# A change to a kernel

A Trainium2 kernel in raw Bass. Each change is traced through the code before it is run; then its result is given, and at the end why.

## The inputs

The reference program's inputs, by name, type and shape:

~~~text
x: float32 [3125, 128]
src: int32 [103125]
dst: int32 [103125]
edge_attr_64: float32 [103125, 64]
L0_gnn_W1: float32 [128, 128]
L0_gnn_b1: float32 [128]
L0_gnn_W2: float32 [128, 128]
L0_gnn_b2: float32 [128]
L1_gnn_W: float32 [128, 128]
L1_gnn_att: float32 [4, 32]
L2_gnn_gamma: float32 [128]
L2_gnn_beta: float32 [128]
L2_gnn_Wl: float32 [128, 256]
L2_gnn_bl: float32 [256]
L2_gnn_Wr: float32 [128, 256]
L2_gnn_br: float32 [256]
L2_gnn_att: float32 [2, 128]
L2_gnn_res_W: float32 [128, 128]
L2_gnn_bias: float32 [128]
L3_gnn_k2f_W: float32 [64, 128]
L3_gnn_Wi: float32 [128, 128]
L3_gnn_bi: float32 [128]
L3_gnn_Wj: float32 [128, 128]
L3_gnn_bj: float32 [128]
L3_gnn_res_int_W1: float32 [3, 128, 128]
L3_gnn_res_int_b1: float32 [3, 128]
L3_gnn_res_int_W2: float32 [3, 128, 128]
L3_gnn_res_int_b2: float32 [3, 128]
L3_gnn_dense_W: float32 [128, 128]
L3_gnn_dense_b: float32 [128]
L3_gnn_u: float32 [128]
L3_gnn_res_at_W1: float32 [2, 128, 128]
L3_gnn_res_at_b1: float32 [2, 128]
L3_gnn_res_at_W2: float32 [2, 128, 128]
L3_gnn_res_at_b2: float32 [2, 128]
~~~

## The kernel

This version passes the check below. Parts that the changes do not touch are left out, as marked.

~~~python
import math
from contextlib import ExitStack
import numpy as np
import concourse.bass as bass
from concourse import mybir
ALU = mybir.AluOpType
ACT = mybir.ActivationFunctionType
AX = mybir.AxisListType
F32 = mybir.dt.float32
I32 = mybir.dt.int32
BF16 = mybir.dt.bfloat16
FP16 = mybir.dt.float16
P = 128
F = 128
WIN = 20
PARTS = 3
# ... lines 17 to 20 left out
SENT = SUB - 1
RING = 4
DEEP = 6
# ... lines 24 to 27 left out
NEAR = 2.0 ** 97
CHUNK = 512
BANKS = 8
GROUP = 24
# ... lines 32 to 39 left out
def ceil_div(a, b):
    return -(-a // b)
# ... lines 42 to 45 left out
def over_tiles(eng, tiles, stages, head=1, ring=RING):
# ... lines 47 to 61 left out
def wait_count(eng, sem, count):
    if not isinstance(count, int) or count > 0:
        eng.wait_ge(sem, count)
# ... lines 65 to 69 left out
        self.tiles = ins["src_flat"].shape[0]
# ... lines 71 to 75 left out
        self.heads, self.stride, self.cells = heads, stride, heads * stride
# ... lines 77 to 87 left out
    def sem(self, name):
        s = self.ctx.enter_context(self.nc.semaphore(f"{self.name}_{name}"))
        self.sems.append(s)
        return s
# ... lines 92 to 118 left out
def load_everything(k):
    nc, ins = k.nc, k.ins
    B, T, N = k.blocks, k.tiles, k.n_nodes
    k.bank = [k.ctx.enter_context(nc.psum_tensor(f"bank{i}", [P, CHUNK], F32)) for i in range(BANKS)]
# ... lines 123 to 126 left out
    k.acc = k.sb("acc", [P, 2, N])
# ... lines 128 to 149 left out
    k.small = k.sb("small", [P, 16])
# ... lines 151 to 154 left out
    k.rows = k.wide[:, :, :].rearrange("p a n -> p (a n)")[:, 0:T * WIN]
# ... lines 156 to 214 left out
    k.sums = [nc.dram_tensor(f"sums{j}", [N + P, F], F32).ap() for j in range(SENT)]
# ... lines 216 to 220 left out
    matrices, rows, columns = (k.sb(name, [P, ins[name].shape[1]]) for name in ("matrices", "rows", "columns"))
# ... lines 222 to 225 left out
        for name, width in names:
# ... lines 227 to 342 left out
def place_windows(k):
    nc, T = k.nc, k.tiles
    with Stage(k, "windows") as st:
        placed, local = st.sem("placed"), st.sem("local")
        with st.block() as block:
            @block.vector
            def _(dve):
                dve.tensor_scalar(k.base[:, :], k.first[:, :], k.win_off[:, 0:1], None, ALU.add).then_inc(placed, 1)
                dve.wait_ge(placed, 1)
                dve.tensor_tensor(k.local[:, :].rearrange("p (t j) -> p t j", j=SUB),
                                  k.dst_f[:, :].rearrange("p (t j) -> p t j", j=SUB),
                                  k.base[:, :].unsqueeze(2).to_broadcast([P, T, SUB]),
                                  ALU.subtract).then_inc(local, 1)
# ... lines 356 to 367 left out
class Locals:
    def __init__(self, st):
        self.placed, self.local, self.limited = st.sem("placed"), st.sem("local"), st.sem("limited")
        self.turned, self.copied, self.stored = st.sem("local_turned"), st.sem("local_copied"), st.sem("local_stored")
def place(k, dve, lo):
    dve.tensor_scalar(k.base[:, :], k.first[:, :], k.win_off[:, 0:1], None, ALU.add).then_inc(lo.placed, 1)
    dve.wait_ge(lo.placed, 1)
    dve.tensor_tensor(k.local[:, :].rearrange("p (t j) -> p t j", j=SUB),
                      k.dst_f[:, :].rearrange("p (t j) -> p t j", j=SUB),
                      k.base[:, :].unsqueeze(2).to_broadcast([P, k.tiles, SUB]), ALU.subtract).then_inc(lo.local, 1)
# ... lines 378 to 388 left out
def store_locals(k, sp, lo):
    flat = k.local_rows.rearrange("t (j e) -> (t j) e", e=P)
    for b, at, n in local_blocks(k):
        sp.wait_ge(lo.copied, b + 1)
        sp.dma_start(flat[at:at + n, :], local_copies(k)[0:n, at:at + P]).then_inc(lo.stored, 16)
    sp.wait_ge(lo.stored, 16 * len(local_blocks(k)))
def choose_passes(k, n_edges):
# ... lines 396 to 398 left out
    with Stage(k, "choice") as st:
        counted, summed, step = st.sem("counted"), st.sem("summed"), st.sem("step")
        with st.block() as block:
            @block.vector
            def _(dve):
                dve.tensor_reduce(k.small[:, 0:1], k.member[:, :], AX.X, ALU.add).then_inc(counted, 1)
# ... lines 405 to 410 left out
                dve.tensor_scalar(k.rebuild_i[:, :], k.small[:, 1:2], float(1 - k.tiles), float(k.tiles),
                                  ALU.mult, ALU.add)
                dve.tensor_scalar(k.win_step[:, :], k.small[:, 1:2], float(-WIN), float(WIN), ALU.mult, ALU.add)
                dve.tensor_scalar(k.first[:, :], k.first[:, :], k.small[:, 1:2], None, ALU.mult)
            @block.tensor
            def _(pe):
                pe.wait_ge(counted, 1)
                pe.matmul(k.bank[0][:, 0:1], k.ones[:, :], k.small[:, 0:1], start=True,
# ... lines 419 to 431 left out
class Rows:
    def __init__(self, weight, bias, table, parts):
        self.weight, self.bias, self.table, self.parts = weight, bias, table, parts
        self.width = weight.shape[1]
def project(k, name, src, jobs, clears=(), residual=None, late=(), fetch=()):
    J, cs = len(jobs), chunks(k.n_nodes)
    width = jobs[0].width
    per = CHUNK // width
    units = [(lo, min(lo + per, k.blocks)) for lo in range(0, k.blocks, per)]
    U, S = len(units), RING
    split = J - 1
# ... lines 443 to 446 left out
    def columns(u):
        return (units[u][1] - units[u][0]) * width
    def rows(u, i):
        n = columns(u)
        kept = held[:, u * CHUNK:u * CHUNK + n] if jobs[i].table is not None else flat(u % S)[:, 0:n]
        return kept.rearrange("p (b f) -> p b f", f=width)
    def rest(u):
        return flat(u % S)[:, CHUNK:CHUNK + columns(u)].rearrange("p (b f) -> p b f", f=width)
    def piece(u):
        size = PARTS * CHUNK
        return pieces[:, (u % S) * size:(u % S) * size + PARTS * columns(u)].rearrange("p (b c f) -> p b c f",
                                                                                      c=PARTS, f=width)
    def bank(n):
        return k.bank[n % BANKS]
    with Stage(k, name) as st:
        ready, taken, cut1, cut2 = st.sem("ready"), st.sem("taken"), st.sem("cut1"), st.sem("cut2")
# ... lines 463 to 468 stand in the diff
            def _(pe):
                for u, (lo, hi) in enumerate(units):
                    for i, job in enumerate(jobs):
                        n = u * J + i
                        wait_count(pe, taken, n + 1 - BANKS)
                        for b in range(lo, hi):
                            mm = pe.matmul(bank(n)[:, (b - lo) * width:(b - lo + 1) * width],
                                           src[:, b * P:(b + 1) * P], job.weight, start=True, stop=True)
                        mm.then_inc(ready, 1)
                if residual is not None:
                    pe.wait_ge(taken, U * J)
                    for c, (lo, hi) in enumerate(cs):
                        pe.matmul(k.bank[c][:, 0:hi - lo], residual[0], src[:, lo:hi], start=True,
# ... lines 482 to 508 stand in the diff
                    if n < U:
                        act.wait_ge(taken, n * J + split + 1)
                        wait_count(act, stored[n % S], 16 * (n // S))
                        act.copy(piece(n)[:, :, 0, :], rows(n, split)).then_inc(rounded[0], 1)
                    if 0 <= n - 1 < U:
                        act.wait_ge(cut1, n)
                        act.copy(piece(n - 1)[:, :, 1, :], rest(n - 1)).then_inc(rounded[1], 1)
                    if n - 2 >= 0:
                        act.wait_ge(cut2, n - 1)
                        act.copy(piece(n - 2)[:, :, 2, :], rest(n - 2)).then_inc(rounded[2], 1)
                if residual is not None:
                    for c, (lo, hi) in enumerate(cs):
                        act.wait_ge(residual_ready, c + 1)
                        act.activation(residual[2][:, lo:hi], k.bank[c][:, 0:hi - lo], ACT.Identity,
# ... lines 523 to 539 stand in the diff
                    lo, hi = units[u]
                    for i, job in enumerate(jobs):
                        if job.table is not None:
                            sp.wait_ge(taken, u * J + i + 1)
                            sp.dma_start(job.table[lo * P:hi * P, :].rearrange("(b p) f -> p b f", p=P),
                                         rows(u, i)).then_inc(kept, 16)
                def store_pieces(u):
                    lo, hi = units[u]
                    sp.wait_ge(rounded[2], u + 1)
                    sp.dma_start(jobs[split].parts[lo * P:hi * P, :, :].rearrange("(b p) c f -> p b c f", p=P),
                                 piece(u)).then_inc(stored[u % S], 16)
                for to, held_in in fetch:
                    sp.dma_start(to, held_in).then_inc(fetched, 16)
                for n in range(U + 3):
                    if n < U:
# ... lines 555 to 557 left out
                wait_count(sp, kept, 16 * U * sum(job.table is not None for job in jobs))
                wait_count(sp, fetched, 16 * len(fetch))
                for i in range(S):
                    sp.wait_ge(stored[i], 16 * ceil_div(U - i, S))
def split_rows(k, name, rows, rest, parts, late=(), clears=()):
    width = rows.shape[1] // k.blocks
    groups = [(b, min(b + 5, k.blocks)) for b in range(0, k.blocks, 5)]
    G = len(groups)
    def cut(a, g):
        return a[:, groups[g][0] * width:groups[g][1] * width]
    with Stage(k, name) as st:
        rounded, left = ([st.sem(f"rounded{c}") for c in range(PARTS)],
                         [st.sem(f"left{c}") for c in range(PARTS - 1)])
        with st.block() as block:
            @block.scalar
            def _(act):
                for g in range(G):
                    act.copy(cut(parts[0], g), cut(rows, g)).then_inc(rounded[0], 1)
                for c in range(1, PARTS):
                    for g in range(G):
                        act.wait_ge(left[c - 1], g + 1)
                        act.copy(cut(parts[c], g), cut(rest, g)).then_inc(rounded[c], 1)
            @block.vector
            def _(dve):
                for c in range(PARTS - 1):
                    for g in range(G):
                        dve.wait_ge(rounded[c], g + 1)
                        if c > 0:
                            dve.wait_ge(left[c - 1], g + 1)
                        dve.tensor_tensor(cut(rest, g), cut(rows if c == 0 else rest, g), cut(parts[c], g),
                                          ALU.subtract).then_inc(left[c], 1)
            @block.sync
            def _(sp):
                for table, zeros, zeroed in clears:
                    sp.dma_start(table, zeros).then_inc(zeroed, 16)
                for landed, count in late:
                    sp.wait_ge(landed, count)
        st.sems.extend(landed for landed, count in late)
def normalise(k, name, src, dst, relu=False, weigh=None, turned=None, func=None, scale=1.0, bias=0.0, total=None):
    B, cs = k.blocks, chunks(k.n_nodes)
# ... lines 598 to 607 left out
    with Stage(k, name) as st:
# ... lines 609 to 612 left out
        turned_ready, taken, totalled = st.sem("turned_ready"), st.sem("taken"), st.sem("totalled")
        with st.block() as block:
            @block.vector
            def _(dve):
# ... lines 617 to 626 left out
                dve.tensor_tensor(apart, half_stats[:, :, 1], half_stats[:, :, 4], ALU.subtract).then_inc(step, 1)
# ... lines 628 to 658 left out
            def _(act):
                act.preload_act_table_set("sqrt_and_others")
                act.wait_ge(varied, 1)
                act.activation(root, var, ACT.Sqrt, bias=k.eps[:, 0:1], scale=1.0 / F).then_inc(rooted, 1)
                act.wait_ge(offset_ready, 1)
                for g in by_scalar:
                    at = span(g)
                    for b in range(at.start, at.stop):
                        a = act.activation(dst[:, b, :], src[:, b, :], ACT.Relu if relu else ACT.Identity,
                                           bias=offset[:, b:b + 1], scale=inverse[:, b:b + 1])
                    a.then_inc(act_normed, 1)
                if turned is not None:
                    for g, (lo, hi) in enumerate(cs):
                        act.wait_ge(turned_ready, g + 1)
                        if func is None:
                            act.copy(turned[:, lo:hi], k.bank[g][:, 0:hi - lo]).then_inc(taken, 1)
# ... lines 675 to 713 left out
def gather_sems(st, ring=RING):
# ... lines 715 to 718 left out
def repeated(k, one_pass, rows=False):
# ... lines 720 to 725 left out
def count_degrees(k):
# ... lines 727 to 747 left out
    def one_pass():
        with Stage(k, "deg") as st:
            placed, local_ready, same_ready = st.sem("placed"), st.sem("local_ready"), st.sem("same_ready")
            turned, taken, numbered, step = st.sem("turned"), st.sem("taken"), st.sem("numbered"), st.sem("step")
            group_tallied, copied = st.sem("group_tallied"), st.sem("copied")
            low_ready, high_ready, added = st.sem("low_ready"), st.sem("high_ready"), st.sem("added")
            with st.block() as block:
# ... lines 755 to 835 left out
                def _(act):
                    act.wait_ge(turned, 1)
                    for i, (at, n) in enumerate(halves):
                        last = act.copy(base_of[0:n, i:i + 1], based[0:n, i:i + 1])
# ... lines 840 to 875 left out
def over_groups(eng, tiles, lags, body):
    full, rest = tiles // GROUP, tiles % GROUP
# ... lines 878 to 972 left out
def build_counts(k, parts):
    def one_pass():
        count_cells(k)
        with Stage(k, "build") as st:
            hot_ready, counted, evicted = st.sem("hot_ready"), st.sem("counted"), st.sem("evicted")
            summed, kept, adds_begun, added = st.sem("summed"), st.sem("kept"), st.sem("adds_begun"), st.sem("added")
            stored = [st.sem(f"stored{i}") for i in range(2)]
# ... lines 980 to 1066 left out
        hot_ready, counted, evicted, stored, free = (st.sem("hot_ready"), st.sem("counted"), st.sem("evicted"),
                                                     st.sem("stored"), st.sem("free"))
# ... lines 1069 to 1093 left out
def sum_counted(k, parts):
    def one_pass():
        count_cells(k)
        rebuild_counts(k)
        with Stage(k, "counted") as st:
            loaded = [st.sem(f"loaded{i}") for i in range(2)]
            summed, kept, adds_begun, added = st.sem("summed"), st.sem("kept"), st.sem("adds_begun"), st.sem("added")
            with st.block() as block:
# ... lines 1102 to 1112 left out
                def _(pe):
                    def sums(now):
# ... lines 1115 to 1138 left out
def load_pair(k, sp, table, ends, pairs, windows, dst_loaded, win_loaded, pair):
    width = table.shape[2]
# ... lines 1141 to 1147 left out
def load_window(k, sp, table, at, dst_loaded, win_loaded, t):
    width = table.shape[2]
# ... lines 1150 to 1156 left out
def scatter_filtered(k, table):
    attr = k.ins["attr_rows"]
    last = SENT
    full = k.out.shape[0] // CHUNK
    tail = k.out.shape[0] - full * CHUNK
    joint, rows_bank = k.bank[full], k.bank[full + 1]
    m = k.acc[:, 0, :]
    def one_pass():
        load_sources(k)
        with Stage(k, "filt") as st:
# ... lines 1167 to 1188 left out
            with st.block() as block:
# ... lines 1190 to 1207 left out
                def _(pe):
                    def rows(t):
                        pe.wait_ge(onehot_t_ready, t.t + 1)
                        pe.wait_ge(win_loaded[t.slot], (t.rounds + 1) * 16)
                        wait_count(pe, msg_ready, t.t)
                        pe.sem_inc(products_begun, 1)
                        for j in range(SUB):
                            mm = pe.matmul(rows_bank[:, j * F:(j + 1) * F],
                                           k.onehot_t[t.two][:, j * P:(j + 1) * P],
                                           k.window[t.slot][:, 0:F], start=True, stop=True)
                        mm.then_inc(rows_ready, 1)
# ... lines 1219 to 1257 left out
                def _(act):
# ... lines 1259 to 1262 left out
                    def split(t):
# ... lines 1264 to 1356 left out
    repeated(k, one_pass, rows=True)
class Part:
# ... lines 1359 to 1361 left out
    def piece(self, i):
        lo = i * BATCH
        return lo, min(lo + BATCH, self.size)
    def columns(self, table):
        return table[:, bass.ds(self.first, self.size)]
class RunningMerge:
    STEPS = 9
    def __init__(self, k, st):
        self.k, self.a, self.heads, self.cells = k, k.soft1, HEADS1, k.soft1.cells
        self.planes = k.partial[:, :].rearrange("p (z t n) -> p z t n", z=2, n=WIN)
        self.new, self.change = k.best[0:1, 0:HEADS1], k.best[0:1, HEADS1:2 * HEADS1]
        self.step, self.raised, self.scaled = st.sem("m_step"), st.sem("m_raised"), st.sem("m_scaled")
        self.rescaled, self.added = st.sem("m_rescaled"), st.sem("m_added")
        self.tail_ready = st.sem("m_tail_ready")
# ... lines 1376 to 1390 left out
    def spread_piece(self, pe, part, i, bank):
        pe.wait_ge(self.step, self.at(part, 9))
        lo, hi = part.piece(i)
        pe.matmul(bank[:, 320:320 + (hi - lo) * WIN], self.a.own[:, :], self.k.factor_cells[:, lo * WIN:hi * WIN],
                  start=True, stop=True)
        return pe.matmul(bank[0:self.heads, 400:400 + (hi - lo) * WIN],
                         self.a.own[:, :].rearrange("p (h c) -> p h c", h=self.heads)[:, :, 0],
                         self.k.sum_cells[:, lo * WIN:hi * WIN], start=True, stop=True)
# ... lines 1399 to 1404 left out
    def find_change(self, dve, part):
# ... lines 1406 to 1409 left out
        dve.tensor_tensor(self.change, self.new, k.running[:, :], ALU.subtract).then_inc(self.step, 1)
        dve.wait_ge(self.step, self.at(part, 4))
        dve.tensor_copy(k.running[:, :], self.new).then_inc(self.step, 1)
    def take_best(self, dve, bank):
        k, cells, heads = self.k, self.cells, self.heads
        best, change = bank[:, 320:320 + heads], bank[:, 320 + heads:320 + 2 * heads]
        dve.tensor_tensor(k.small[0:cells, 4:4 + heads], best[0:cells, :],
                          self.a.own[:, :].rearrange("p (h c) -> p h c", h=heads)[:, :, 0], ALU.mult)
        dve.tensor_tensor(k.small[:, 8:8 + heads], change, k.head_mask[:, :], ALU.mult)
        dve.tensor_tensor(k.small[0:heads, 12:12 + heads], change[0:heads, :], k.ident[0:heads, 0:heads],
                          ALU.mult).then_inc(self.step, 1)
    def sum_best(self, dve, part):
        k, cells, heads = self.k, self.cells, self.heads
        dve.wait_ge(self.step, self.at(part, 6))
        dve.tensor_reduce(k.small[0:cells, 0:1], k.small[0:cells, 4:4 + heads], AX.X, ALU.add)
        dve.tensor_reduce(k.small[:, 1:2], k.small[:, 8:8 + heads], AX.X, ALU.add)
        dve.tensor_reduce(k.small[0:heads, 2:3], k.small[0:heads, 12:12 + heads], AX.X,
                          ALU.add).then_inc(self.step, 1)
    def spread_columns(self, dve, part):
        k, cells, n = self.k, self.cells, part.size
        dve.wait_ge(self.raised, part.g + 1)
        sums, factors = part.columns(k.weight_sum[0:cells, :]), part.columns(k.factor)
        place = self.a.place[:, :].unsqueeze(1).to_broadcast([cells, n, WIN])
        dve.tensor_tensor(sums, sums, factors, ALU.mult).then_inc(self.step, 1)
        dve.tensor_tensor(k.factor_cells[:, 0:n * WIN].rearrange("p (t n) -> p t n", n=WIN),
                          factors.unsqueeze(2).to_broadcast([cells, n, WIN]), place, ALU.mult)
        dve.wait_ge(self.step, self.at(part, 8))
        dve.tensor_tensor(k.sum_cells[:, 0:n * WIN].rearrange("p (t n) -> p t n", n=WIN),
                          sums.unsqueeze(2).to_broadcast([cells, n, WIN]), place, ALU.mult).then_inc(self.step, 1)
    def scale_piece(self, dve, part, i, bank):
        lo, hi = part.piece(i)
        tiles = bass.ds(part.first + lo, hi - lo)
        p = self.planes[:, 0, tiles, :].rearrange("p t n -> p (t n)")
        dve.tensor_tensor(p, p, bank[:, 320:320 + (hi - lo) * WIN], ALU.mult)
        dve.tensor_copy(self.planes[0:self.heads, 1, tiles, :].rearrange("p t n -> p (t n)"),
                        bank[0:self.heads, 400:400 + (hi - lo) * WIN]).then_inc(self.scaled, 1)
    def add_tiles(self, dve, part, lo, hi):
        k = self.k
        for i, at in zip(range(lo, hi), window_bases(k, dve, part.first + lo, hi - lo)):
            wait_count(dve, self.added, part.first + i)
            w = k.acc[:, :, bass.ds(at, WIN)]
            dve.tensor_tensor(w, w, self.planes[:, :, bass.ds(part.first + i, 1), :].rearrange("p z t n -> p z (t n)"),
                              ALU.add).then_inc(self.added, 1)
    def raise_change(self, act, part):
        k, cells, heads = self.k, self.cells, self.heads
        act.wait_ge(self.step, self.at(part, 7))
        act.activation(part.columns(k.factor), part.columns(k.neg_top[0:cells, :]), ACT.Exp,
                       bias=k.small[0:cells, 0:1], scale=-1.0)
        act.activation(k.small[:, 1:2], k.small[:, 1:2], ACT.Exp)
        act.activation(k.small[0:heads, 2:3], k.small[0:heads, 2:3], ACT.Exp).then_inc(self.raised, 1)
    def rescale(self, act, part, i):
        k, half = self.k, self.k.n_nodes // 2
        act.wait_ge(self.raised, part.g + 1)
        wait_count(act, self.added, part.first)
        lo = i % 2 * half
        lanes, factor = (slice(0, P), k.small[:, 1:2]) if i < 2 else (slice(0, self.heads), k.small[0:self.heads, 2:3])
        sums = k.acc[lanes, i // 2, lo:lo + half]
        act.mul(sums, sums, factor).then_inc(self.rescaled, 1)
    def beside_turn(self, pe, t, bank):
# ... lines 1469 to 1475 left out
        elif t.slot >= 9:
            self.spread_piece(pe, part, t.slot - 9, bank)
    def read_turn(self, dve, t, bank):
# ... lines 1479 to 1483 left out
        elif t.slot == 4:
            self.take_best(dve, bank)
        elif t.slot >= 9:
            self.scale_piece(dve, part, t.slot - 9, bank)
    def behind_turn(self, dve, t):
        part, past = self.of(t, 1), self.of(t, 2)
        if past is not None and t.slot < 4:
            if t.slot == 0:
                dve.wait_ge(self.scaled, 3 * past.g + 3)
                dve.wait_ge(self.rescaled, 4 * past.g + 4)
            self.add_tiles(dve, past, t.slot * ADDS, t.slot * ADDS + ADDS)
# ... lines 1495 to 1500 left out
        elif t.slot == 4:
            self.sum_best(dve, part)
        elif t.slot == 7:
            self.spread_columns(dve, part)
    def beside_keeping(self, act, t):
        part = self.of(t, 1)
        if part is None:
            return
        if t.slot == 4:
            self.raise_change(act, part)
        elif 5 <= t.slot < 9:
            self.rescale(act, part, t.slot - 5)
    def tail(self):
# ... lines 1514 to 1525 stand in the diff
        self.spread_best(pe, last, banks[1]).then_inc(self.tail_ready, 1)
        self.spread_piece(pe, last, 0, banks[0]).then_inc(self.tail_ready, 1)
# ... lines 1528 to 1534 stand in the diff
        self.find_least(dve, last)
        for i in (1, 2):
            dve.wait_ge(self.tail_ready, i)
            self.scale_piece(dve, past, i, banks[i - 1])
# ... lines 1539 to 1566 stand in the diff
    cells, heads, stride = a.cells, a.heads, a.stride
    ring, held = (DEEP + 2, DEEP + 2) if gat else (2 * DEEP, DEEP)
    pairs = [pair[:, :] for pair in k.dst_pair] + ([k.more_pair] if gat else [])
    windows = [window[:, :] for window in k.window] + (k.more_windows if gat else [])
    places = [hot[:, :] for hot in k.onehot_t] + [k.more_places if gat else k.zact[0][:, 1, :].bitcast(BF16)[:, 0:TILE]]
    def rows(t):
        if gat:
            return (k.g + k.more_g)[t.slot]
        both = k.g[t.slot // 2][:, :, :].rearrange("p j f -> p (j f)")
        return both[:, t.slot % 2 * TILE:(t.slot % 2 + 1) * TILE].rearrange("p (j f) -> p j f", f=F)
# ... lines 1577 to 1608 left out
    with Stage(k, name) as st:
# ... lines 1610 to 1616 left out
        raised_ready, turned, weight_ready = st.sem("raised_ready"), st.sem("turned"), st.sem("weight_ready")
        sums_ready, kept = st.sem("sums_ready"), st.sem("kept")
# ... lines 1619 to 1622 left out
        merge = None if gat else RunningMerge(k, st)
        with st.block() as block:
# ... lines 1625 to 1635 left out
            def _(pool):
                for n in range(k.tiles):
                    t = Tile(n, n % ring, n // ring)
                    wait_count(pool, sums_ready, n + 1 - ring)
                    gather(k, pool, table, rows(t), gathers_begun, rows_loaded, t)
            @block.tensor
            def _(pe):
                turn_locals(k, pe, lo)
                def features(t):
# ... lines 1645 to 1647 left out
                    g = rows(t)
# ... lines 1649 to 1672 left out
                def turn(t):
                    pe.wait_ge(raised_ready, t.t + 1)
                    wait_count(pe, weight_ready, t.t if gat else t.t - 1)
                    pe.sem_inc(turns_begun, 1)
                    if merge:
                        merge.beside_turn(pe, t, merge_bank(t))
# ... lines 1679 to 1681 left out
                    mm.then_inc(turned, 1)
                def turn_top(t):
                    pe.wait_ge(cells_ready, t.t + 1)
                    wait_count(pe, best, t.t)
                    wait_count(pe, top_kept, t.t)
                    pe.sem_inc(turns_begun, 1)
                    pe.matmul(top_bank(t), a.own[lanes(t), :], k.top_cells[lanes(t), :], start=True,
                              stop=True).then_inc(top_turned, 1)
# ... lines 1690 to 1695 stand in the diff
                            for h in range(heads):
                                mm = pe.matmul(sum_bank(t)[own_cells(h), :], weights(t)[:, j, own_cells(h)],
                                               g[:, j, h * F:(h + 1) * F], start=(j == 0), stop=(j == SUB - 1))
                    else:
                        for j in range(SUB):
                            mm = pe.matmul(sum_bank(t), g[:, j, :], weights(t)[:, j, :], start=(j == 0),
                                           stop=(j == SUB - 1))
                    mm.then_inc(sums_ready, 1)
                def turn_sums(t):
                    pe.wait_ge(copied, t.t + 1)
                    wait_count(pe, kept, t.t)
                    pe.sem_inc(turns_begun, 1)
                    pe.transpose(turned_bank(t), k.tile_rows[t.two][:, :],
                                 k.ident[0:cells, 0:cells]).then_inc(sums_turned, 1)
                if gat:
                    over_tiles(pe, k.tiles, [(3, scores), (1, features), (6, turn_sums), (4, turn_top), (4, turn),
# ... lines 1712 to 1718 stand in the diff
                def activate(t):
                    act.wait_ge(z_ready, t.t + 1)
                    wait_count(act, score_ready, t.t - 1)
                    if gat:
                        for h in range(a.zs):
                            act.mul(k.zact[t.two][:, h, :], z_bank(t, h)[:, :], 0.2).then_inc(slope_ready, 1)
                    else:
                        act.activation(k.zact[t.two][:, 0, :], z_bank(t, 0)[:, :], ACT.Tanh).then_inc(act_ready, 1)
                def raise_scores(t):
                    act.wait_ge(top_ready, t.t + 1)
                    wait_count(act, turned, t.t - 1)
                    act.activation(raised(t), score_bank(t), ACT.Exp, bias=k.neg_top[lanes(t), bass.ds(t.t, 1)],
# ... lines 1731 to 1735 left out
                def keep_sums(t):
# ... lines 1737 to 1742 left out
                    m.then_inc(kept, 1)
                def merge_steps(t):
                    merge.beside_keeping(act, t)
                if gat:
                    over_tiles(act, k.tiles, [(3, raise_scores), (1, activate), (5, copy_sums)], ring=ring)
                else:
                    over_tiles(act, k.tiles, [(3, raise_scores), (1, activate), (5, keep_sums),
                                              (5, merge_steps)], head=3, ring=ring)
                    merge.tail_raise(act)
            @block.vector
            def _(dve):
                place(k, dve, lo)
                dve.wait_ge(lo.limited, 1)
                if merge:
# ... lines 1757 to 1781 left out
                def edge_weights(t):
                    dve.wait_ge(turned, t.t + 1)
                    if merge:
                        if t.slot == 9 and (not isinstance(t.rounds, int) or t.rounds > 0):
                            dve.wait_ge(kept, t.rounds * ring)
                        merge.read_turn(dve, t, merge_bank(t))
                    wait_count(dve, sums_ready, t.t - 1)
                    dve.tensor_copy(k.edge_rows[t.two][:, 0:SUB * cells], weight_bank(t)).then_inc(weight_ready, 1)
                    if merge:
                        merge.behind_turn(dve, t)
                def best_of_nodes(t):
                    at = window_base(k, dve, t)
                    dve.wait_ge(top_turned, t.t + 1)
                    dve.tensor_copy(k.rows[0:heads, bass.ds(t.t * WIN, WIN)], top_bank(t)).then_inc(top_kept, 1)
                    wait_count(dve, best, t.t)
                    m = k.node_top[:, bass.ds(at, WIN)]
                    dve.tensor_tensor(m, m, top_bank(t), ALU.max).then_inc(best, 1)
                def keep_sums(t):
                    dve.wait_ge(sums_turned, t.t + 1)
                    dve.tensor_copy(a.partial[:, :, bass.ds(t.t, 1), :].rearrange("p z t n -> p z (t n)"),
                                    turned_bank(t).rearrange(
                                        "p (z c) -> p z c", z=heads)[:, :, 0:WIN]).then_inc(kept, 1)
                if gat:
                    over_tiles(dve, k.tiles, [(3, tops), (0, onehots), (6, keep_sums), (1, leaky),
# ... lines 1806 to 1813 stand in the diff
                             columns[0:a.lanes, bass.ds(g.t, n)].unsqueeze(2).to_broadcast([a.lanes, n, WIN]),
                             a.place[:, :].unsqueeze(1).to_broadcast([a.lanes, n, WIN]), ALU.mult)
def tiles_of(flat, g):
    return flat[:, bass.ds(g.t * WIN, g.size * WIN)]
def merge_gat(k):
    a, heads, cells = k.soft2, HEADS2, k.soft2.cells
    flat = k.rows[0:heads, :]
    half = GROUP // 2
    with Stage(k, "gatm") as st:
        lowered, raised, sums_ready = [st.sem(f"lowered{i}") for i in range(2)], st.sem("raised"), st.sem("sums_ready")
        spread_ready, scaled, rows_ready = st.sem("spread_ready"), st.sem("scaled"), st.sem("rows_ready")
# ... lines 1825 to 1829 left out
        def lower(eng, g, i, at):
            m = flat[:, bass.ds((g.t + i) * WIN, WIN)]
            return eng.tensor_tensor(m, m, k.node_top[:, bass.ds(at, WIN)], ALU.subtract)
        def own_tiles(g, lo, hi):
            return (0, 0) if g is None else (min(lo, g.size), min(hi, g.size))
        def lower_and_add(eng, now, past, first, last, lowered, add):
            lo, hi = own_tiles(now, first, last)
# ... lines 1837 to 1852 left out
        with st.block() as block:
            @block.vector
            def _(dve):
                def spread_and_add(now, past):
                    if past is not None:
# ... lines 1858 to 1865 left out
                        m.then_inc(scaled, 1)
# ... lines 1867 to 1869 left out
                    if past is not None:
                        dve.wait_ge(scaled, past.g + 1)
# ... lines 1872 to 1890 left out
            def _(pe):
                def spreads(now):
# ... lines 1893 to 1897 left out
                    wait_count(pe, scaled, now.g - 1)
# ... lines 1899 to 1905 left out
            def _(pool):
                def rows(now, past):
                    if past is not None:
                        pool.wait_ge(rows_ready, past.g + 1)
                    def add(i, at):
                        wait_count(pool, rows_added, past.t + i)
                        z = k.node_sum[:, bass.ds(at, WIN)]
                        pool.tensor_tensor(z, z, kept_rows(past)[:, i * WIN:(i + 1) * WIN],
                                           ALU.add).then_inc(rows_added, 1)
                    lower_and_add(pool, now, past, half, GROUP, lowered[1], add)
                over_groups(pool, k.tiles, (0, 2), rows)
                pool.wait_ge(rows_added, k.tiles)
def divide_additive(k):
    B, heads, c = k.blocks, HEADS1, F // HEADS1
    cs = chunks(k.n_nodes)
    with Stage(k, "div1") as st:
        sums_turned, step, ready, taken = st.sem("sums_turned"), st.sem("step"), st.sem("ready"), st.sem("taken")
        with st.block() as block:
            @block.tensor
            def _(pe):
# ... lines 1926 to 1929 left out
                for i, (lo, hi) in enumerate(cs):
# ... lines 1931 to 1933 left out
                    mm.then_inc(ready, 1)
            @block.vector
            def _(dve):
# ... lines 1937 to 1941 left out
                for i, (lo, hi) in enumerate(cs):
                    n = (hi - lo) // P
                    part = k.wide[:, 1, lo:hi]
                    dve.wait_ge(ready, i + 1)
                    dve.tensor_tensor(part.rearrange("p (b c) -> p b c", c=c),
                                      k.bank[i][:, 0:hi - lo].rearrange("p (b c) -> p b c", c=c),
                                      k.inverse[:, lo // P * heads:hi // P * heads].unsqueeze(2).to_broadcast(
                                          [P, n * heads, c]), ALU.mult).then_inc(taken, 1)
# ... lines 1950 to 1953 left out
def divide_gat(k):
    B, heads = k.blocks, HEADS2
    cs = chunks(k.n_nodes)
    srcs = [k.acc[:, 0, :], k.acc[:, 1, :], k.fb]
    shares = k.wide[:, 1, :]
    with Stage(k, "div2") as st:
        sums_turned, step, ready = st.sem("sums_turned"), st.sem("step"), st.sem("ready")
# ... lines 1961 to 2018 left out
def gcn_layer(k):
# ... lines 2020 to 2027 left out
    clears = [(table[0:N, :].rearrange("(b p) f -> p b f", p=P), zeros.unsqueeze(1).to_broadcast([P, B, F]), k.zeroed)
              for table in k.sums] + [(table[N:N + P, :], zeros, k.zeroed) for table in k.sums]
    split_rows(k, "parts0", own_rows, k.wide[:, 1, :], parts,
               late=[(k.rest_loaded, 16 * len(k.late_loads))], clears=clears)
# ... lines 2032 to 2035 left out
def first_convolution(k, parts):
    units = [(lo // P, hi // P) for lo, hi in chunks(k.n_nodes)]
    U = len(units)
    rows, room, sums = k.wide[:, 0, :], k.wide[:, 1, :], k.acc[:, 0, :]
    def columns(a, u):
        return a[:, units[u][0] * P:units[u][1] * P]
# ... lines 2042 to 2045 left out
    with Stage(k, "conv1") as st:
        product_ready, shifted, scaled, turned = (st.sem("product_ready"), st.sem("shifted"), st.sem("scaled"),
                                                  st.sem("turned"))
        rounded = [st.sem(f"rounded{c}") for c in range(PARTS)]
        left, kept = [st.sem(f"left{c}") for c in range(PARTS - 1)], st.sem("kept")
# ... lines 2051 to 2122 left out
def second_convolution(k):
    units = [(lo // P, hi // P) for lo, hi in chunks(k.n_nodes)]
    U = len(units)
    pooled = [u for u in range(U) if u % 2 == 1]
    direct = [u for u in range(U) if u % 2 == 0]
    logits, sums = k.wide[:, 0, :].rearrange("p (b f) -> p b f", f=F), k.acc[:, 0, :]
    top, total, inverse = k.stat, k.stat2, k.inverse[:, 0:k.blocks]
    with Stage(k, "conv2") as st:
        product_ready, shifted, topped, raised = (st.sem("product_ready"), st.sem("shifted"), st.sem("topped"),
                                                  st.sem("raised"))
        inverted, scaled, added, pool_added = st.sem("inverted"), st.sem("scaled"), st.sem("added"), st.sem("pool_added")
# ... lines 2134 to 2192 left out
def additive_layer(k):
    normalise(k, "n1", k.x, k.h, turned=k.fa, func=ACT.Relu)
    project(k, "proj", k.fa, [Rows(k.w["L1_gnn_W"][:, :], None, k.table1, k.parts1)],
            clears=[(k.acc[:, :, :], 0.0), (k.running[:, :], NEAR)], fetch=[(k.sources[:, :], k.ins["src_edges"])])
    def one_pass():
        attend(k, "add", k.soft1, k.table1, k.parts1)
    repeated(k, one_pass, rows=True)
    divide_additive(k)
def gat_layer(k):
# ... lines 2202 to 2204 left out
    normalise(k, "n2i", k.h, inner, turned=k.fa, func=ACT.Relu, scale=w["L2_gnn_gamma"][:, 0:1],
              bias=w["L2_gnn_beta"][:, 0:1], total=k.x)
    project(k, "sides", k.fa, [Rows(w["L2_gnn_Wl"][:, :], w["L2_gnn_bl"][:, :], k.table2, None),
                               Rows(w["L2_gnn_Wr"][:, :], w["L2_gnn_br"][:, :], None, k.parts2)],
            clears=[(k.acc[:, :, :], 0.0), (k.weight_sum[:, :], 0.0)], residual=(w["L2_gnn_res_W"][:, :], w["L2_gnn_bias"][:, 0:1], k.fb),
            late=[(k.node_sum, 0.0), (k.node_top, -NEAR)])
# ... lines 2211 to 2213 left out
    repeated(k, one_pass, rows=True)
    divide_gat(k)
def ssp_linear(k, name, src, weight, bias, dst, residual, scratch, keep=None):
    cs = chunks(k.n_nodes)
    low, soft = scratch
    soft = keep if keep is not None else soft
    with Stage(k, name) as st:
        folded, raised, logged, soft_ready = st.sem("folded"), st.sem("raised"), st.sem("logged"), st.sem("soft_ready")
        ready, taken = st.sem("ready"), st.sem("taken")
# ... lines 2223 to 2261 left out
        self.src, self.dst, self.residual = src, dst, residual
        self.weight, self.bias = k.w[weight][:, :], k.w[bias][:, 0:1]
def ssp_chain(k, name, layers, soft, shifted):
    cs = chunks(k.n_nodes)
# ... lines 2266 to 2268 left out
    kept = [last is None or last.residual is not None for last in lasts]
# ... lines 2270 to 2282 left out
        joined, ready, rows_ready, scaled = st.sem("joined"), st.sem("ready"), st.sem("rows_ready"), st.sem("scaled")
# ... lines 2284 to 2354 left out
def load_sources(k):
# ... lines 2356 to 2359 left out
    N = k.n_nodes
# ... lines 2361 to 2363 left out
    k.split = [pieces[:, i * 2 * F:(i + 1) * 2 * F].bitcast(BF16)[:, 0:PARTS * F].rearrange("p (c f) -> p c f", f=F)
               for i in range(2)]
    k.rest = [pieces[:, (4 + i) * F:(5 + i) * F] for i in range(2)]
# ... lines 2367 to 2389 left out
    B, units = k.blocks, [(lo // P, hi // P) for lo, hi in chunks(k.n_nodes)]
# ... lines 2391 to 2441 left out
    n, units = k.out.shape[0], [(lo // P, hi // P) for lo, hi in chunks(k.n_nodes)]
    full = n // P
    with Stage(k, "out") as st:
        turned, added, stored = st.sem("turned"), st.sem("added"), st.sem("stored")
# ... lines 2446 to 2485 left out
def kernel(**inputs):
# ... lines 2487 to 2494 left out
    blocks, tiles = ceil_div(n, P), ceil_div(n_edges, 2 * TILE) * 2
# ... lines 2496 to 2534 left out
    ins = {name: nc.dram_tensor(f"in_{name}", a.shape, _mybir.dt.from_np(a.dtype), kind="ExternalInput").ap()
# ... lines 2536 to 2540 left out
~~~

## The check

Each version is built for the chip and then run in the instruction-level simulator with its race detector on. The run must end, and the outputs must be finite and agree with the reference within bounds. A version can fail by a data race, a semaphore race, a deadlock, NaN or inf, wrong values, a read of memory that it has not written, or a refusal by the build. The simulator fills memory that was never written with NaN and refuses most reads of bytes that still belong to an earlier tile.

## Change 1, to the kernel above

~~~diff
--- before.py
+++ after.py
@@ -463,6 +463,7 @@
         rounded = [st.sem(f"rounded{c}") for c in range(PARTS)]
         stored, kept = [st.sem(f"stored{i}") for i in range(S)], st.sem("kept")
         residual_ready, residual_taken, cleared = st.sem("residual_ready"), st.sem("residual_taken"), st.sem("cleared")
+        pool_cleared = st.sem("pool_cleared")
         fetched = st.sem("fetched")
         with st.block() as block:
             @block.tensor
@@ -482,27 +483,27 @@
                                   stop=True).then_inc(residual_ready, 1)
             @block.vector
             def _(dve):
-                for ap, value in clears:
-                    dve.memset(ap, value).then_inc(cleared, 1)
-                for u in range(U):
-                    for i, job in enumerate(jobs):
-                        n = u * J + i
-                        dve.wait_ge(ready, n + 1)
-                        if job.table is None:
-                            wait_count(dve, cut1, u + 1 - S)
-                        got = bank(n)[:, 0:columns(u)].rearrange("p (b f) -> p b f", f=width)
-                        if job.bias is None:
-                            dve.tensor_copy(rows(u, i), got).then_inc(taken, 1)
-                        else:
-                            dve.tensor_tensor(rows(u, i), got, job.bias.unsqueeze(1).to_broadcast(
-                                [P, units[u][1] - units[u][0], width]), ALU.add).then_inc(taken, 1)
+                for n in range(U + 2):
+                    if n < U:
+                        for i, job in enumerate(jobs):
+                            dve.wait_ge(ready, n * J + i + 1)
+                            if job.table is None:
+                                wait_count(dve, cut1, n + 1 - S)
+                            got = bank(n * J + i)[:, 0:columns(n)].rearrange("p (b f) -> p b f", f=width)
+                            if job.bias is None:
+                                dve.tensor_copy(rows(n, i), got).then_inc(taken, 1)
+                            else:
+                                dve.tensor_tensor(rows(n, i), got, job.bias.unsqueeze(1).to_broadcast(
+                                    [P, units[n][1] - units[n][0], width]), ALU.add).then_inc(taken, 1)
+                    if n - 2 >= 0:
+                        dve.wait_ge(rounded[1], n - 1)
+                        dve.tensor_tensor(rest(n - 2), rest(n - 2), piece(n - 2)[:, :, 1, :],
+                                          ALU.subtract).then_inc(cut2, 1)
                 if residual is not None:
                     dve.wait_ge(residual_ready, len(cs))
-                    for i in range(S):
-                        dve.wait_ge(stored[i], 16 * ceil_div(U - i, S))
-                for ap, value in late:
+                for ap, value in late[0::2]:
                     dve.memset(ap, value).then_inc(cleared, 1)
-                wait_count(dve, cleared, len(clears) + len(late))
+                wait_count(dve, cleared, len(late[0::2]))
             @block.scalar
             def _(act):
                 for n in range(U + 2):
@@ -523,17 +524,19 @@
                                        bias=residual[1]).then_inc(residual_taken, 1)
             @block.gpsimd
             def _(pool):
-                for n in range(U + 1):
-                    if n < U:
-                        pool.wait_ge(rounded[0], n + 1)
-                        wait_count(pool, rounded[2], n + 1 - S)
-                        pool.tensor_tensor(rest(n), rows(n, split), piece(n)[:, :, 0, :],
-                                           ALU.subtract).then_inc(cut1, 1)
-                    if n > 0:
-                        pool.wait_ge(rounded[1], n)
-                        pool.tensor_tensor(rest(n - 1), rest(n - 1), piece(n - 1)[:, :, 1, :],
-                                           ALU.subtract).then_inc(cut2, 1)
-                pool.wait_ge(cut2, U)
+                for ap, value in clears:
+                    pool.memset(ap, value).then_inc(pool_cleared, 1)
+                for n in range(U):
+                    pool.wait_ge(rounded[0], n + 1)
+                    wait_count(pool, rounded[2], n + 1 - S)
+                    pool.tensor_tensor(rest(n), rows(n, split), piece(n)[:, :, 0, :], ALU.subtract).then_inc(cut1, 1)
+                if late[1::2]:
+                    pool.wait_ge(ready, U * J)
+                    wait_count(pool, residual_ready, 0 if residual is None else len(cs))
+                for ap, value in late[1::2]:
+                    pool.memset(ap, value).then_inc(pool_cleared, 1)
+                pool.wait_ge(cut1, U)
+                wait_count(pool, pool_cleared, len(clears) + len(late[1::2]))
             @block.sync
             def _(sp):
                 def store_rows(u):
@@ -1514,12 +1517,14 @@
         last = self.parts() - 1
         assert self.k.tiles - last * 2 * DEEP == 10
         return Part(self.k, last - 1), Part(self.k, last)
-    def tail_turns(self, pe, weight_ready):
+    def finish_spreads(self, pe, t):
+        if isinstance(t.t, int) and t.t == self.k.tiles - 1:
+            past, last = self.tail()
+            for i in (1, 2):
+                self.spread_piece(pe, past, i, self.k.bank[3 + i][:, :]).then_inc(self.tail_ready, 1)
+    def tail_turns(self, pe):
         past, last = self.tail()
         banks = [self.k.bank[4][:, :], self.k.bank[5][:, :]]
-        pe.wait_ge(weight_ready, self.k.tiles)
-        self.spread_piece(pe, past, 1, banks[0]).then_inc(self.tail_ready, 1)
-        self.spread_piece(pe, past, 2, banks[1]).then_inc(self.tail_ready, 1)
         pe.wait_ge(self.scaled, 3 * past.g + 2)
         self.turn_least(pe, last, banks[0]).then_inc(self.tail_ready, 1)
         pe.wait_ge(self.scaled, 3 * past.g + 3)
@@ -1528,7 +1533,7 @@
         self.spread_piece(pe, last, 1, banks[1]).then_inc(self.tail_ready, 1)
         pe.wait_ge(self.scaled, 3 * last.g + 1)
         self.spread_piece(pe, last, 2, banks[0]).then_inc(self.tail_ready, 1)
-    def tail_reads(self, dve):
+    def tail_reads(self, dve, kept):
         k = self.k
         past, last = self.tail()
         banks = [k.bank[4][:, :], k.bank[5][:, :]]
@@ -1539,28 +1544,29 @@
         dve.wait_ge(self.tail_ready, 3)
         self.take_least(dve, banks[0])
         self.find_change(dve, last)
+        dve.wait_ge(self.tail_ready, 4)
+        self.take_best(dve, banks[1])
+        self.sum_best(dve, last)
         dve.wait_ge(self.scaled, 3 * past.g + 3)
         dve.wait_ge(self.rescaled, 4 * past.g + 4)
         self.add_tiles(dve, past, 0, DEEP)
-        dve.wait_ge(self.tail_ready, 4)
-        self.take_best(dve, banks[1])
-        self.sum_best(dve, last)
+        self.spread_columns(dve, last)
         self.add_tiles(dve, past, DEEP, past.size)
-        self.spread_columns(dve, last)
         dve.wait_ge(self.added, last.first)
-        sums = k.acc[0:self.heads, 1, :]
         dve.tensor_scalar(k.acc[:, 0, :], k.acc[:, 0, :], k.small[:, 1:2], None, ALU.mult).then_inc(self.rescaled, 1)
-        dve.tensor_scalar(sums, sums, k.small[0:self.heads, 2:3], None, ALU.mult).then_inc(self.rescaled, 1)
+        dve.wait_ge(kept, k.tiles)
         for i in range(3):
             dve.wait_ge(self.tail_ready, 5 + i)
             self.scale_piece(dve, last, i, banks[i % 2])
         dve.wait_ge(self.scaled, 3 * last.g + 3)
-        dve.wait_ge(self.rescaled, 4 * last.g + 2)
+        dve.wait_ge(self.rescaled, 4 * last.g + 3)
         self.add_tiles(dve, last, 0, last.size)
         dve.wait_ge(self.added, k.tiles)
     def tail_raise(self, act):
         past, last = self.tail()
         self.raise_change(act, last)
+        self.rescale(act, last, 2)
+        self.rescale(act, last, 3)
 def attend(k, name, a, table, table_dst):
     gat = a.zs > 1
     width = F * a.zs
@@ -1690,6 +1696,8 @@
                 def sums(t):
                     pe.wait_ge(weight_ready, t.t + 1)
                     wait_count(pe, copied if gat else kept, t.t if gat else t.t - 1)
+                    if merge:
+                        merge.finish_spreads(pe, t)
                     g = rows(t)
                     if gat:
                         for j in range(SUB):
@@ -1712,7 +1720,7 @@
                                              (5, sums)], ring=ring)
                 else:
                     over_tiles(pe, k.tiles, [(3, scores), (1, features), (4, turn), (5, sums)], head=3, ring=ring)
-                    merge.tail_turns(pe, weight_ready)
+                    merge.tail_turns(pe)
             @block.scalar
             def _(act):
                 copy_locals(k, act, lo)
@@ -1806,8 +1814,7 @@
                                               (4, best_of_nodes), (4, edge_weights)], ring=ring)
                 else:
                     over_tiles(dve, k.tiles, [(0, onehots), (3, tops), (4, edge_weights)], head=3, ring=ring)
-                    dve.wait_ge(kept, k.tiles)
-                    merge.tail_reads(dve)
+                    merge.tail_reads(dve, kept)
 def scale_columns(k, dve, a, out, columns, g):
     n = g.size
     return dve.tensor_tensor(out[0:a.lanes, 0:n * WIN].rearrange("p (t n) -> p t n", n=WIN),
~~~

### Trace

1. Hunks in order.
   - `project`: adds the semaphore `pool_cleared`.
   - `project`, vector: `clears` leave. The loop runs to `U + 2` and takes over the second cut (`rest`, `piece[:, :, 1, :]`, `cut2`). The `stored[i]` waits before `late` go, and only `late[0::2]` stays.
   - `project`, gpsimd: gets `clears`, the first cut only, and `late[1::2]` behind `ready` and `residual_ready`.
   - `finish_spreads`: two spreads into banks 4 and 5, called in `sums` of the last tile. `tail_turns` loses them and its `weight_ready` wait.
   - `tail_reads`: `take_best`/`sum_best` move ahead of the `scaled`/`rescaled` waits, and `spread_columns` moves between the adds. One rescale stays on vector, and the wait is now `4 * last.g + 3`.
   - `tail_raise`: adds `rescale(act, last, 2)` and `(…, 3)`.
   - `attend`: `dve.wait_ge(kept, k.tiles)` moves from before `tail_reads` to the middle of it.

2. Project cuts, S = 4.
   - n = 0: vector copies unit 0 out of PSUM; scalar rounds it (`rounded[0]` = 1); gpsimd cuts it (`cut1` = 1).
   - n = 2: vector copies unit 2, then waits `rounded[1]` >= 1. Scalar makes that in its iteration 1, after `taken` for unit 1 and `cut1` >= 1. Both come from earlier work, so no cycle forms.
   - n = U + 1: the wait is `rounded[1]` >= U for unit U - 1, the last increment there is.
   - The in-place write of `rest(n - 2)` follows scalar's read of it through `rounded[1]`, and gpsimd's write through `cut1`.

3. Slot reuse. Gpsimd writes `rest(n)` after `rounded[2]` >= n + 1 - S, which needs `cut2` of unit n - 4. Vector overwrites `rows(n)` after `cut1` >= n - 3. Scalar overwrites piece 1 of unit n only after `cut1` of n, hence after `cut2` of n - 4. With gpsimd no longer waiting on `cut2`, its last increment is still consumed by scalar's `rounded[2]` and then by the sync queue's `stored`. These close.

4. Clears on gpsimd. `k.acc`, `k.running` and `k.weight_sum` are SBUF tensors, legal for that engine, since only PSUM is barred to it. `wait_count(pool, pool_cleared, len(clears) + len(late[1::2]))` counts 2 + 0 in `proj` and 2 + 1 in `sides`. Vector's count is 0, then 1.

5. Late memsets. Do `node_sum` or `node_top` share bytes with `pieces`, which the store DMAs read? The removed waits on `stored[i]` would have covered that. What remains covers the reads of `src` by TensorE. The layouts are in left-out lines, so this stays undecided.

6. `finish_spreads`. At t = tiles - 1, `sums` has waited `weight_ready` >= tiles, the same value the removed line used. Banks are 3 + 1 = 4 and 3 + 2 = 5, as before. Could `sum_bank` be 4 or 5, so that vector's early reads collide? The old tail wrote banks 4 and 5 right after the last sums with no wait on `kept`, which would have hit scalar's read of that bank, so `sum_bank` is elsewhere. Whether the last `t.t` is a Python int depends on `over_tiles`, whose body is left out.

7. What did `kept` >= tiles cover at the head of `tail_reads`? First, the planes. `scale_piece(past, 1)` and `(past, 2)` need tiles below `last.first`. At slot 9 `edge_weights` already ran `dve.wait_ge(kept, t.rounds * ring)`, which is `last.first`. The last part's planes are scaled only after the moved wait. Those reads are ordered.

8. Second, `k.small`. Scalar runs `beside_keeping` at lag 5: slots 5 to 8 of the last round do `rescale(past, 0..3)`. The last part has ten tiles, slots 0 to 9, so slot 8 is tile tiles - 2. `rescale(past, 3)` reads `k.small[0:heads, 2:3]` as its scale and increments `rescaled` to 4 * past.g + 4. Its place on scalar is after `keep_sums(tiles - 2)` and before `keep_sums(tiles - 1)`.

9. `sum_best(dve, last)` writes `k.small[0:heads, 2:3]` with a `tensor_reduce`. Before the change, `kept` >= tiles and then `dve.wait_ge(self.rescaled, 4 * past.g + 4)` both preceded it. Now both stand after it.

10. Does another chain reach `rescale(past, 3)`?
    - `tail_ready` 1 to 4 come from TensorE at or after the last `sums`, whose wait is `kept` >= t.t - 1 = tiles - 2. That value is reached by `keep_sums(tiles - 3)`, the slot 7 tile. Its own `merge_steps`, `rescale(past, 2)`, comes after, and `rescale(past, 3)` later still.
    - `turned` >= tiles needs `raise_scores(tiles - 1)` at step tiles + 2; stage order puts it before that step's `rescale(past, 2)`, and `rescale(past, 3)` is at step tiles + 3.
    - `weight_ready` and `scaled` come from vector itself. `sum_best` waits only on `step`, which every printed line increments from vector.
    - The `kept` wait at slot 9 is older.
    - `find_least`, `turn_least`, `spread_best` and the start of `find_change` are partly left out. In the normal round the slot-0 `rescaled` wait covers them, so no need for one inside them is visible.

11. Scope of that finding. `small[:, 1:2]` is read by `rescale(past, 0)` and `(past, 1)`, slots 5 and 6, both issued on scalar before `keep_sums(tiles - 3)`. ScalarE's queue is strict FIFO, and that column is at least preceded in issue. Column 2 is not: the reads of `rescale(past, 2)` and `(past, 3)` and vector's write have no edge between them. The Trainium skill's overview of the architecture says engines run independently and meet only through semaphores.

12. Rest of the tail. Scalar's `rescale(last, 2)` waits `added` >= `last.first` and follows `raise_change` on its own queue. It touches `acc[0:heads, 1]`, while vector scales `acc[:, 0]`. Increments for the last part are 1 + 2 = 3, matching `4 * last.g + 3`. `spread_columns` waits `raised`, and its overwrite of `factor_cells` follows `tail_ready` 2. `take_best` from bank 5 precedes `step` 9, which gates the next spread. These close.

13. Weighing. The project rewrite holds except for the unseen layout behind the `stored` waits. The tail reorder puts vector's write of `k.small[0:heads, 2:3]` ahead of the only waits that ordered scalar's reads for the previous part. The race detector is expected to report that pair, or else an overlap of the late memsets with the piece stores. A left-out wait inside the merge helpers is the main way this could still pass. The forecast is a data race.

Verdict before the run: it fails with a data race (chance of passing: 27 in 100).

### Result

The version failed with a data race.

~~~text
RaceCondition: Single-core race (core 0)
WRITE(small) without proper synchronization with prior op READ(small) which is Activation instruction #2084, but this WRITE is only synchronized with Activation instructions through #2078.
Prior Instruction I-17340 : ACT Activation wait:S[add_m_added]>=180 out=[dt.float32@acc_set+4800:[[6400, 4], [1, 1600]]] in=[dt.float32@acc_set+4800:[[6400, 4], [1, 1600]], 0, dt.float32@small_set+2:[[16, 4], [1, 1]], 0] func=ActivationFunctionType.Identity  update:S[add_m_rescaled]++1
Current Instruction I-18648 : DVE TensorReduce out=[dt.float32@small_set+2:[[16, 4], [1, 1]]] in=[dt.float32@small_set+12:[[16, 4], [1, 4]]] op=AluOpType.add axis=AxisListType.X  update:S[add_m_step]++1
~~~

## Trying a fix

Steps 8 to 10 found this pair. Activation #2084, with `add_m_added` >= 180 and acc at 4800, is `rescale(past, 3)` reading `small` column 2; I-18648 is the third reduce of `sum_best(dve, last)`. Vector has to wait for that `rescaled` count before `sum_best`, not after it.

~~~diff
--- before.py
+++ after.py
@@ -1547,7 +1547,7 @@
         dve.wait_ge(self.tail_ready, 4)
         self.take_best(dve, banks[1])
+        dve.wait_ge(self.rescaled, 4 * past.g + 4)
         self.sum_best(dve, last)
         dve.wait_ge(self.scaled, 3 * past.g + 3)
-        dve.wait_ge(self.rescaled, 4 * past.g + 4)
         self.add_tiles(dve, past, 0, DEEP)
         self.spread_columns(dve, last)
~~~

The count `4 * past.g + 4` is reached only by scalar's four rescales of the previous part, so it covers every read of columns 1 and 2 before `sum_best` writes them. None of those rescales needs a later vector step, so no deadlock should form, and no count changes. The main risk is a hidden second fault: the late memsets in `sides` no longer wait for `stored`, and the layout that decides this is not printed. Chance of passing: 77 in 100.

The patched version passed the check.

The run confirms that moving the `rescaled` wait removes the reported race, and that no second fault stood behind it in this check; the patched version was not run on a chip. The patch cures the fault. It gives up only the overlap of `sum_best` with the last scalar rescales of the previous part. The passing run includes the late memsets, though no run tested that hunk alone.

## Why change 1 failed

Before the change, `dve.wait_ge(kept, k.tiles)` and `dve.wait_ge(self.rescaled, 4 * past.g + 4)` both preceded `sum_best(dve, last)`. The rule comes from the message, that a write must be synchronized with the prior read, and from the Trainium skill's overview: engines synchronize only through semaphores. On a chip nothing orders the pair either, so a late ScalarE could scale by a raw difference instead of its exponential; not run.

The trace in hindsight. The forecast was right, by the real cause. Steps 8 to 10 decided it and hold. Step 11 adds `rescale(past, 2)`; the message names only the instruction of `rescale(past, 3)`, so the second pair is likely, not shown.

Step 5 left open whether late memsets meet the piece stores. The patched version keeps those lines and passes, so the simulator finds no race there; the layout stays unprinted. Steps 6 and 10 leaned on left-out bodies (`over_tiles`, `find_least`, `turn_least`, `spread_best`); the message settles that no hidden wait covered the read.

To carry over. When a tail is reordered so that a scratch write moves ahead of semaphore waits, list every other engine's last read and last write of those columns, here the read of a per-partition scale operand, and find a wait, direct or through another engine, that covers its completion before the write's new place.
